# A change to a kernel

A Trainium2 kernel in raw Bass. Each change is traced through the code before it is run; then its result is given, and at the end why.

## The inputs

The reference program's inputs, by name, type and shape:

~~~text
x: float32 [16, 64, 256]
ctx_2048: float32 [16, 64, 256]
mask_BxSxS2_ff0: float32 [16, 64, 64]
g_xattn: float32 [2]
g_ffn: float32 [2]
L0_xattn_Wq: float32 [256, 256]
L0_xattn_bq: float32 [256]
L0_xattn_Wk: float32 [256, 256]
L0_xattn_bk: float32 [256]
L0_xattn_Wv: float32 [256, 256]
L0_xattn_bv: float32 [256]
L0_ffn_w_gate: float32 [1024, 256]
L0_ffn_w_up: float32 [1024, 256]
L0_ffn_w_down: float32 [256, 1024]
L0_ffn_ln_weight: float32 [1024]
L1_xattn_ln_w: float32 [256]
L1_xattn_ln_b: float32 [256]
L1_xattn_wq: float32 [2048, 256]
L1_xattn_wq_scale: float32 []
L1_xattn_q_in_scale: float32 [256]
L1_xattn_wqx: float32 [2048, 256]
L1_xattn_wqx_scale: float32 []
L1_xattn_qx_in_scale: float32 [256]
L1_xattn_wk: float32 [1024, 256]
L1_xattn_wk_scale: float32 []
L1_xattn_k_in_scale: float32 [256]
L1_xattn_wv: float32 [1024, 256]
L1_xattn_wv_scale: float32 []
L1_xattn_v_in_scale: float32 [256]
L1_xattn_w_kv_x: float32 [2048, 256]
L1_xattn_qln_w: float32 [128]
L1_xattn_qln_b: float32 [128]
L1_xattn_kln_w: float32 [128]
L1_xattn_kln_b: float32 [128]
L1_xattn_qxln_w: float32 [128]
L1_xattn_qxln_b: float32 [128]
L1_xattn_kxln_w: float32 [128]
L1_xattn_kxln_b: float32 [128]
L1_xattn_wproj: float32 [256, 4096]
L1_xattn_proj_w_scale: float32 []
L1_xattn_proj_in_scale: float32 []
L1_xattn_proj_smooth: float32 [4096]
L1_ffn_W1: float32 [7, 256, 256]
L1_ffn_Wg: float32 [7, 256, 256]
L1_ffn_W2: float32 [7, 256, 256]
L1_ffn_Ws1: float32 [256, 256]
L1_ffn_Wsg: float32 [256, 256]
L1_ffn_Ws2: float32 [256, 256]
L1_ffn_gate_w: float32 [256, 7]
L1_ffn_gate_b: float32 [7]
L1_ffn_biases: float32 [7]
~~~

## The kernel

This version passes the check below. Parts that the changes do not touch are left out, as marked.

~~~python
from contextlib import ExitStack, contextmanager
from itertools import islice
import concourse.bass as bass
from concourse import mybir
F32 = mybir.dt.float32
F32R = mybir.dt.float32r
BF16 = mybir.dt.bfloat16
U16 = mybir.dt.uint16
ALU = mybir.AluOpType
ACT = mybir.ActivationFunctionType
AX = mybir.AxisListType
P = 128
# ... lines 13 to 23 left out
FP8_LEAST = 1.5 * 2.0 ** -6
FP8_SHIFT = 2.0 ** 20
# ... lines 26 to 39 left out
def flamingo_program(nc, t):
    ctx = ExitStack()
    with ctx:
# ... lines 43 to 53 left out
        with ExitStack() as right, ExitStack() as left:
# ... lines 55 to 62 left out
            with phase_semaphores(nc) as take:
                over_context.begin(left, take)
                gqa_pass(nc, t, k, over_tokens, following=over_context)
# ... lines 66 to 129 left out
class Ternary:
# ... lines 131 to 136 left out
    def begin(self, c, take):
# ... lines 138 to 143 left out
        self.inverse_done, self.scaled, self.clipped = take("tern_inverse_done"), take("tern_scaled"), take("tern_clipped")
# ... lines 145 to 148 left out
    def on_scalar(self, act, n):
        act.wait_ge(self.loaded[n], 16)
        self.nc.scalar.activation(self.values[n][:], self.raw[n][:], ACT.Abs, accum_out=self.colsum[:, n:n + 1]).then_inc(self.colsum_done, 1)
# ... lines 152 to 162 left out
    def clipping(self, dve, n):
        dve.wait_ge(self.scaled, n + 1)
        self.nc.vector.tensor_scalar(self.raw[n][:], self.raw[n][:], -1.0, MAGIC, ALU.max, ALU.add).then_inc(self.clipped, 1)
    def rounding(self, dve, n):
        dve.wait_ge(self.clipped, n + 1)
# ... lines 168 to 173 left out
class PassWeights:
    CH = 512
# ... lines 176 to 270 left out
    def scale(self, dve):
        V = self.nc.vector
# ... lines 273 to 280 left out
        V, s = self.nc.vector, self.sums[:, n % self.STAGES, :]
# ... lines 282 to 293 left out
    def on_vector(self):
        yield self.scale
# ... lines 296 to 300 left out
    def high(self, act, n):
        kind, at = self.kinds[n][0], self.slot(n)
        if kind in "qk":
            act.wait_ge(self.centred, self.centred_count(n))
        self.arrived(act, n)
        if kind == "p":
            last = self.nc.scalar.activation(self.p_hi[:, 4 * at:4 * at + 4, :].rearrange("p h f -> p (h f)"), self.stage[n % self.STAGES][:], ACT.Copy)
        else:
            for c_ in range(KT):
                last = self.nc.scalar.activation(self.w_hi[at][:, c_, :], self.stage[n % self.STAGES][:, c_ * self.CH:(c_ + 1) * self.CH],
                                                 ACT.Copy, scale=self.sc[:, "qkv".index(kind), c_:c_ + 1])
        last.then_inc(self.hi_done, 1)
    def on_scalar(self):
        yield lambda act: act.wait_ge(self.scales, 4 if self.cross else 6)
        for n in range(len(self.kinds)):
            if self.split[n]:
                yield lambda act, n=n: self.high(act, n)
# ... lines 318 to 535 left out
def bitnet(nc, t, k, tern, weights):
    with phase_semaphores(nc) as take, ExitStack() as c:
# ... lines 538 to 652 left out
        def _(act):
            steps = weights.on_scalar()
            for s in range(GROUPS):
# ... lines 656 to 664 left out
                for n in range(2 * ST):
# ... lines 666 to 669 left out
                    nc.scalar.activation(silu[:, n % 2, :], gp[n % 2][:], ACT.Silu, scale=dg[:, j:j + 1]).then_inc(q["silu_done"], 1)
# ... lines 671 to 720 left out
def quantize_tokens(nc, t, k):
    with phase_semaphores(nc) as take, ExitStack() as c:
# ... lines 723 to 726 left out
        N = ST * P
# ... lines 728 to 731 left out
        yb, kb, big = sb("yb", [P, 4, N], BF16), sb("kb", [P, 4, N], BF16), sb("big", [P, 4, N])
        ln1, ln2 = LayerNorm(nc, c, take, "n_ln1", k), LayerNorm(nc, c, take, "n_ln2", k)
        tp = [c.enter_context(nc.psum_tensor(f"n_tp{i}", [P, N], F32)) for i in range(GROUPS * KT)]
        q = {n: sem(n) for n in ("loaded", "inv_done", "normed", "normed2", "turned", "lnT_done", "y_done", "clipped", "abs_done",
                                 "k_done", "big_done", "xq_done")}
# ... lines 737 to 744 left out
        def _(pool):
            def subtract(u):
                s, w = u // W, u % W
                pool.wait_ge(q["big_done"], u + 1)
                nc.gpsimd.tensor_tensor(k["xq"][:, w // KT, w % KT, s * N:(s + 1) * N], big[:, u % 4, :], kb[:, u % 4, :],
# ... lines 750 to 759 left out
        def _(dve):
# ... lines 761 to 766 left out
            def round_two(u0):
                two = (u0, u0 + 1)
                for u in two:
                    dve.wait_ge(q["y_done"], u + 1)
                    V.tensor_scalar(yb[:, u % 4, :], yb[:, u % 4, :], FP8_MAX, -FP8_MAX, ALU.min, ALU.max).then_inc(q["clipped"], 1)
                for u in two:
                    if u >= 4:
                        dve.wait_ge(q["xq_done"], u - 3)
                    dve.wait_ge(q["clipped"], u + 1)
                    V.tensor_scalar(kb[:, u % 4, :].bitcast(U16), yb[:, u % 4, :].bitcast(U16), 0x7FFF, None,
                                    ALU.bitwise_and).then_inc(q["abs_done"], 1)
                for u in two:
                    dve.wait_ge(q["abs_done"], u + 1)
                    V.tensor_scalar(kb[:, u % 4, :], kb[:, u % 4, :], FP8_LEAST, FP8_SHIFT, ALU.max, ALU.mult).then_inc(q["k_done"], 1)
                for u in two:
                    dve.wait_ge(q["k_done"], u + 1)
                    V.tensor_tensor(big[:, u % 4, :], yb[:, u % 4, :], kb[:, u % 4, :], ALU.add).then_inc(q["big_done"], 1)
# ... lines 784 to 793 left out
        def _(act):
            def turned(s):
                act.wait_ge(q["turned"], s + 1)
                for c_ in range(KT):
                    nc.scalar.activation(lnT[:, s, c_, :], tp[s * KT + c_][:], ACT.Identity, bias=lb[:, c_:c_ + 1],
                                         scale=lw[:, c_:c_ + 1]).then_inc(q["lnT_done"], 1)
            def over_scale(u):
# ... lines 801 to 804 left out
                nc.scalar.activation(yb[:, u % 4, :], lnT[:, s, w % KT, :], ACT.Copy, scale=inv[:, w:w + 1]).then_inc(q["y_done"], 1)
# ... lines 806 to 821 left out
def gqa_pass(nc, t, k, weights, following=None):
    cross = weights.cross
    L = "x2" if cross else "c2"
    with phase_semaphores(nc) as take, ExitStack() as c:
# ... lines 826 to 831 left out
        CH = 512
# ... lines 833 to 850 left out
        yb, kb, big = sb("yb", [P, 2, 2 * CH], BF16), sb("kb", [P, 2, 2 * CH], BF16), sb("big", [P, 2, 2 * CH])
# ... lines 852 to 860 left out
        names = ("ctx_loaded", "xqc_done", "ctxc_done", "qkv_done", "turned", "sc_done", "pt_done", "pv_done", "y_done", "sq_done", "tev_done",
                 "vev_done", "exp_done", "ptev_done", "ss_done", "qn_done", "max_done", "sub_done", "sum_done", "rec_done",
                 "pn_done", "q1_done", "clipped", "abs_done", "k_done", "big_done", "cat_done", "x_done", "ve_done", "rs_done")
# ... lines 864 to 874 left out
        with nc.Block() as block:
            @block.sync
            def _(sp):
# ... lines 878 to 884 left out
                if following:
                    following.load_small(sp, t)
                    sp.wait_ge(q["qkv_done"], TILES * NC)
                    following.load(sp, t, range(NN))
                    following.load_rest(sp, t)
            @block.gpsimd
            def _(pool):
# ... lines 892 to 910 left out
                def fp8(n, h):
# ... lines 912 to 914 left out
                    G.tensor_tensor(cat[:, h].rearrange("p h (b s) -> p b h s", b=2), big[:, h, :].rearrange("p (b h s) -> p b h s", b=2, s=SEQ),
                                    kb[:, h, :].rearrange("p (b h s) -> p b h s", b=2, s=SEQ), ALU.subtract).then_inc(q["cat_done"], 1)
# ... lines 917 to 921 left out
                    copy_context(0, 0)
                    copy_context(1, 1)
                    for i in range(NN):
                        rstd(n, i, first)
                    if cross:
                        pool.wait_ge(q["ctx_loaded"], 32)
                def both(n, par, first):
                    prepare = cross and first
                    rstd(n + 1, 0, False)
                    rstd(n + 1, 1, False)
                    if not (isinstance(n, int) and n == TILES - 2):
                        copy_tile(n + 2, par, True)
                        copy_context(n + 2, par)
                    normalise(n, 0)
                    if prepare:
                        weights.low_output(pool, NN)
                    rstd(n + 1, 2, False)
                    rstd(n + 1, 3, False)
                    normalise(n, 1)
                    if prepare:
                        weights.low_output(pool, NN + 1)
                    rstd(n + 1, 4, False)
                    rstd(n + 1, 5, False)
                    fp8(n, 0)
                    if prepare:
                        weights.low_output(pool, NN + 2)
                    fp8(n, 1)
                    if prepare:
                        weights.low_output(pool, NN + 3)
                def alone(n, par):
                    def centre(*chunks):
                        for m in chunks if following else ():
                            following.centre(pool, m)
                    normalise(n, 0)
                    centre(0)
                    normalise(n, 1)
                    centre(1, 2)
                    fp8(n, 0)
                    centre(3, 4)
                    fp8(n, 1)
                    centre(5)
                run(pool, ahead, both, alone, lambda n: None)
            @block.vector
            def _(dve):
                V = nc.vector
                def sums(n, i):
                    dve.wait_ge(q["sq_done"], n * NN + i + 1)
                    V.tensor_reduce(ss[:, i % 2, :], sq[:, i % 2, :].rearrange("p (h d) -> p h d", d=D), AX.X, ALU.add).then_inc(q["ss_done"], 1)
                    dve.wait_ge(q["ss_done"], n * NN + i + 1)
                    V.tensor_scalar(ve[:, i % 2, :], ss[:, i % 2, :], 1.0 / D, LN_EPS, ALU.mult, ALU.add).then_inc(q["ve_done"], 1)
                def scale(n, i, first):
                    dve.wait_ge(q["rs_done"], n * NN + i + 1)
                    if not (first and i < 2):
                        dve.wait_ge(q["turned"], n * NN + i - 1)
                    V.tensor_tensor(qn[:, i % 2, :].rearrange("p (h d) -> p h d", d=D), proj[PROJ_BANK[i]][:].rearrange("p (h d) -> p h d", d=D),
                                    bcast(rs[:, i % 2, :], 2, D), ALU.mult).then_inc(q["qn_done"], 1)
                def less_max(n, h, first):
                    dve.wait_ge(q["sc_done"], n * 2 + h + 1)
                    s3 = sp_[:].rearrange("p (g s) -> p g s", s=SEQ)
                    V.tensor_reduce(mx[:, h, :], s3, AX.X, ALU.max).then_inc(q["max_done"], 1)
                    dve.wait_ge(q["max_done"], n * 2 + h + 1)
                    if not first:
                        dve.wait_ge(q["pt_done"], n * 2 + h - 1)
                    V.tensor_tensor(ex[:, h, :].rearrange("p (g s) -> p g s", s=SEQ), s3, bcast(mx[:, h, :], 2, SEQ),
                                    ALU.subtract).then_inc(q["sub_done"], 1)
                def total(n, h, first):
                    e3 = ex[:, h, :].rearrange("p (g s) -> p g s", s=SEQ)
                    dve.wait_ge(q["exp_done"], n * 2 + h + 1)
                    V.tensor_reduce(sm[:, h, :], e3, AX.X, ALU.add).then_inc(q["sum_done"], 1)
                    dve.wait_ge(q["sum_done"], n * 2 + h + 1)
                    if not first:
                        dve.wait_ge(q["pn_done"], n * 2 + h - 1)
                    V.reciprocal(rc[:, h, :], sm[:, h, :]).then_inc(q["rec_done"], 1)
                def unload(n, h, first):
                    dve.wait_ge(q["pv_done"], n * 2 + h + 1)
                    if not first:
                        dve.wait_ge(q["big_done"], n * 2 + h - 1)
                    V.tensor_tensor(yb[:, h, :].rearrange("p (b h s) -> p b h s", b=2, s=SEQ),
                                    op[:].rearrange("p b (h s) -> p b h s", s=SEQ),
                                    bcast(bcast(ismooth[:, 2 * GH * h:2 * GH * (h + 1)], 1, 2), 3, SEQ), ALU.mult).then_inc(q["q1_done"], 1)
# ... lines 1002 to 1013 stand in the diff
                    tile = k["x"][:].rearrange("p n e -> p (n e)")[:, bass.ds(n * E, E)]
                    dve.wait_ge(q["y_done"], n + 1)
                    V.scalar_tensor_tensor(tile, proj[OUT_BANK][:, 0:E], coef[:, 1:2], tile, ALU.mult, ALU.add).then_inc(q["x_done"], 1)
                def ahead(n, par, first):
                    for i in range(0, NN, 2):
                        sums(n, i)
                        sums(n, i + 1)
                        scale(n, i, first)
                        scale(n, i + 1, first)
                def both(n, par, first):
                    m = n + 1
                    less_max(n, 0, first)
                    sums(m, 0)
                    sums(m, 1)
                    less_max(n, 1, first)
                    scale(m, 0, False)
                    total(n, 0, first)
                    scale(m, 1, False)
                    total(n, 1, first)
                    if not first:
                        add_x(n - 1)
                    sums(m, 2)
                    sums(m, 3)
                    scale(m, 2, False)
                    sums(m, 4)
                    scale(m, 3, False)
                    unload(n, 0, first)
                    sums(m, 5)
                    scale(m, 4, False)
                    rounding(n, 0, first)
# ... lines 1044 to 1049 stand in the diff
                            {"scale": following.scale, "mean": following.mean, "low": following.low}[step](dve, *m)
                    less_max(n, 0, False)
                    prepare(("scale",))
                    total(n, 0, False)
                    less_max(n, 1, False)
                    prepare(("mean", 0))
                    total(n, 1, False)
                    add_x(n - 1)
# ... lines 1058 to 1066 stand in the diff
            def _(act):
                A = nc.scalar
                def square(n, i, first):
                    act.wait_ge(q["qkv_done"], n * NC + i + 1)
                    if not (first and i < 2):
                        act.wait_ge(q["ss_done"], n * NN + i - 1)
                    A.activation(sq[:, i % 2, :], proj[PROJ_BANK[i]][:], ACT.Square).then_inc(q["sq_done"], 1)
                def keep_qk(n, i, par):
                    act.wait_ge(q["turned"], n * NN + i + 1)
                    kind, at = CHUNKS[i]
                    w, at = (0, 4 * at) if kind == "q" else (2, HEADS + 4 * at)
                    A.activation(qkT[:, par, at:at + 4, :], turns[TURN_BANK[i]][:].rearrange("p (h m) -> p h m", h=4), ACT.Identity,
                                 bias=lnp[:, w + 1:w + 2], scale=lnp[:, w:w + 1]).then_inc(q["tev_done"], 1)
                def keep_v(n, i, par):
                    act.wait_ge(q["qkv_done"], n * NC + NN + i + 1)
                    A.activation(v[:, par, i * CH:(i + 1) * CH], proj[PROJ_BANK[NN + i]][:], ACT.Copy).then_inc(q["vev_done"], 1)
                def exponent(n, h):
                    act.wait_ge(q["sub_done"], n * 2 + h + 1)
                    A.activation(ex[:, h, :], ex[:, h, :], ACT.Exp, scale=D ** -0.5).then_inc(q["exp_done"], 1)
# ... lines 1086 to 1091 stand in the diff
                    for i in range(2, NN):
                        keep_qk(n, i - 2, par)
                        square(n, i, first)
                    keep_v(n, 0, par)
                    keep_qk(n, NN - 2, par)
                    keep_v(n, 1, par)
                    keep_qk(n, NN - 1, par)
                def both(n, par, first):
                    m, mp = n + 1, 1 - par
                    prepare = cross and first
                    square(m, 0, False)
                    exponent(n, 0)
                    square(m, 1, False)
                    exponent(n, 1)
                    if prepare:
                        weights.high(act, NN)
                    square(m, 2, False)
                    keep_qk(m, 0, mp)
                    if prepare:
                        weights.high(act, NN + 1)
                    square(m, 3, False)
                    keep_pT(n, 0)
                    if prepare:
                        weights.high(act, NN + 2)
                    square(m, 4, False)
                    keep_qk(m, 1, mp)
                    square(m, 5, False)
                    keep_pT(n, 1)
                    keep_v(m, 0, mp)
                    keep_qk(m, 2, mp)
                    keep_qk(m, 3, mp)
                    if prepare:
# ... lines 1124 to 1138 stand in the diff
                run(act, ahead, both, alone, lambda n: None)
            @block.tensor
            def _(pe):
                T = nc.tensor
                def project(n, i, par, first):
                    if i == 0:
                        pe.wait_ge(q["xqc_done"], n + 1)
                        if cross:
                            pe.wait_ge(q["ctxc_done"], n + 1)
                    if cross and first and i == NN:
                        pe.wait_ge(weights.rest_loaded, 16 * NK)
                    if i == 0 and not first:
                        pe.wait_ge(q["qn_done"], n * NN)
                    if i == 1 and not first:
                        pe.wait_ge(q["vev_done"], n * NK - 1)
                    if i in (2, 3):
                        pe.wait_ge(q["qn_done"], n * NN + i - 1)
                    if i == 4 and not first and not (isinstance(n, int) and n == 1):
                        pe.wait_ge(q["x_done"], n - 1)
                    if i > 4:
                        pe.wait_ge(q["qn_done"], n * NN + i - 2)
                    bank = proj[PROJ_BANK[i]][:]
                    kind, at = CHUNKS[i]
                    if kind == "q" or not cross:
                        v_, at = {"q": (0, at), "k": (1, NQ + at), "v": (2, NN + at)}[kind]
                        for c_ in range(KT):
                            for part in range(2):
                                last = T.matmul(bank, xqc[:, par, v_ * KT + c_, :], (w_hi, w_lo)[part][at][:, c_, :],
                                                start=c_ == 0 and part == 0, stop=c_ == KT - 1 and part == 1)
                    else:
                        at += 0 if kind == "k" else NK
                        for c_ in range(KT):
                            last = T.matmul(bank, ctxc[:, par, c_, :], w_ctx[:, at, c_, :], start=c_ == 0, stop=c_ == KT - 1)
                    last.then_inc(q["qkv_done"], 1)
                def turn(n, i, first):
                    pe.wait_ge(q["qn_done"], n * NN + i + 1)
                    if i == 0 and not first:
                        pe.wait_ge(q["tev_done"], n * NN - 1)
                    if i in (1, 3):
                        pe.wait_ge(q["tev_done"], n * NN + i)
                    if i == 2 and not first:
                        pe.wait_ge(q["ptev_done"], n * 2 - 1)
                    if i == 4:
                        pe.wait_ge(q["tev_done"], n * NN + 2)
                        if not first:
                            pe.wait_ge(q["ptev_done"], n * 2)
                    if i == 5:
                        pe.wait_ge(q["tev_done"], n * NN + 4)
                    bank = turns[TURN_BANK[i]]
                    for h in range(4):
                        out = bank[:, h * P:(h + 1) * P]
                        if CHUNKS[i][0] == "q":
                            out = bank[:].rearrange("p (g b h s) -> p g h b s", g=2, b=2, h=2)[:, h // 2, h % 2]
                        last = T.transpose(out, qn[:, i % 2, h * D:(h + 1) * D], k["ident"][:])
                    last.then_inc(q["turned"], 1)
                def scores(n, h, par, first):
                    pe.wait_ge(q["tev_done"], n * NN + (h + 1) * NN // 2)
                    if not (first and h == 0):
                        pe.wait_ge(q["sub_done"], n * 2 + h)
                    for g in range(GH):
                        kv = h * GH + g
                        for b in range(2):
                            rows = slice(b * SEQ, (b + 1) * SEQ)
                            last = T.matmul(sp_[:, (g * 2 + b) * SEQ:(g * 2 + b + 1) * SEQ], qkT[:, par, 2 * kv + b, :],
                                            qkT[:, par, HEADS + kv, rows], start=True, stop=True)
                    last.then_inc(q["sc_done"], 1)
                def turn_p(n, h, alone):
                    pe.wait_ge(q["pn_done"], n * 2 + h + 1)
                    if h == 0 or alone:
                        pe.wait_ge(q["tev_done"], n * NN + NN)
                    else:
                        pe.wait_ge(q["tev_done"], n * NN + NN + 2)
                    for g in range(GH):
                        last = T.transpose(turns[PROBS_BANK[h]][:, g * P:(g + 1) * P], ex[:, h, g * P:(g + 1) * P], k["ident"][:])
                    last.then_inc(q["pt_done"], 1)
                def attend(n, h, par, first):
                    pe.wait_ge(q["ptev_done"], n * 2 + h + 1)
                    pe.wait_ge(q["vev_done"], n * NK + NK)
                    if not (first and h == 0):
                        pe.wait_ge(q["q1_done"], n * 2 + h)
                    for g in range(GH):
                        kv = h * GH + g
# ... lines 1221 to 1225 left out
                def output(n):
                    if cross and isinstance(n, int) and n == 0:
                        weights.ready(pe, NN + 3)
                    pe.wait_ge(q["cat_done"], n * 2 + 2)
# ... lines 1230 to 1274 left out
def moe(nc, t, k):
    with phase_semaphores(nc) as take, ExitStack() as c:
# ... lines 1277 to 1282 left out
        N, NE, X = ST * P, EXPERTS + 1, EXPERTS
# ... lines 1284 to 1570 left out
~~~

## The check

Each version is built for the chip and then run in the instruction-level simulator with its race detector on. The run must end, and the outputs must be finite and agree with the reference within bounds. A version can fail by a data race, a semaphore race, a deadlock, NaN or inf, wrong values, a read of memory that it has not written, or a refusal by the build. The simulator fills memory that was never written with NaN and refuses most reads of bytes that still belong to an earlier tile.

## Change 1, to the kernel above

~~~diff
--- before.py
+++ after.py
@@ -1002,12 +1002,9 @@
                 def rounding(n, h, first):
                     dve.wait_ge(q["q1_done"], n * 2 + h + 1)
                     V.tensor_scalar(yb[:, h, :], yb[:, h, :], FP8_MAX, -FP8_MAX, ALU.min, ALU.max).then_inc(q["clipped"], 1)
-                    if not first:
-                        dve.wait_ge(q["cat_done"], n * 2 + h - 1)
-                    dve.wait_ge(q["clipped"], n * 2 + h + 1)
-                    V.tensor_scalar(kb[:, h, :].bitcast(U16), yb[:, h, :].bitcast(U16), 0x7FFF, None, ALU.bitwise_and).then_inc(q["abs_done"], 1)
+                def lift(n, h):
                     dve.wait_ge(q["abs_done"], n * 2 + h + 1)
-                    V.tensor_scalar(kb[:, h, :], kb[:, h, :], FP8_LEAST, FP8_SHIFT, ALU.max, ALU.mult).then_inc(q["k_done"], 1)
+                    V.tensor_scalar(kb[:, h, :], kb[:, h, :], FP8_LEAST * FP8_SHIFT, None, ALU.max).then_inc(q["k_done"], 1)
                     dve.wait_ge(q["k_done"], n * 2 + h + 1)
                     V.tensor_tensor(big[:, h, :], yb[:, h, :], kb[:, h, :], ALU.add).then_inc(q["big_done"], 1)
                 def add_x(n):
@@ -1044,6 +1041,8 @@
                     scale(m, 5, False)
                     unload(n, 1, first)
                     rounding(n, 1, first)
+                    lift(n, 0)
+                    lift(n, 1)
                 def alone(n, par):
                     def prepare(*steps):
                         for step, *m in steps if following else ():
@@ -1058,9 +1057,11 @@
                     prepare(("mean", 1), ("mean", 2))
                     unload(n, 0, False)
                     rounding(n, 0, False)
+                    lift(n, 0)
                     prepare(("low", 1), ("mean", 3), ("low", 2), ("mean", 4))
                     unload(n, 1, False)
                     rounding(n, 1, False)
+                    lift(n, 1)
                     prepare(("mean", 5), ("low", 4), ("low", 5))
                 run(dve, ahead, both, alone, add_x)
             @block.scalar
@@ -1086,6 +1087,11 @@
                 def keep_pT(n, h):
                     act.wait_ge(q["pt_done"], n * 2 + h + 1)
                     A.activation(pT[:, h], turns[PROBS_BANK[h]][:].rearrange("p (g m) -> p g m", g=GH), ACT.Copy).then_inc(q["ptev_done"], 1)
+                def magnitude(n, h, first):
+                    act.wait_ge(q["clipped"], n * 2 + h + 1)
+                    if not first:
+                        act.wait_ge(q["cat_done"], n * 2 + h - 1)
+                    A.activation(kb[:, h, :], yb[:, h, :], ACT.Abs, scale=FP8_SHIFT).then_inc(q["abs_done"], 1)
                 def ahead(n, par, first):
                     square(n, 0, first)
                     square(n, 1, first)
@@ -1124,15 +1130,19 @@
                         weights.high(act, NN + 3)
                     keep_v(m, 1, mp)
                     keep_qk(m, 4, mp)
+                    magnitude(n, 0, first)
                     keep_qk(m, 5, mp)
+                    magnitude(n, 1, first)
                 def alone(n, par):
                     exponent(n, 0)
                     exponent(n, 1)
                     keep_pT(n, 0)
+                    magnitude(n, 0, False)
                     if following:
                         act.wait_ge(following.scales, 4)
                         following.high(act, 1)
                     keep_pT(n, 1)
+                    magnitude(n, 1, False)
                     if following:
                         for m in (2, 4, 5):
                             following.high(act, m)
~~~

### Trace

1. The diff, hunk by hunk.
- Hunk 1: DVE `rounding` keeps only the clip of `yb[:, h]`. Its `cat_done` wait, its `clipped` wait and the `bitwise_and` go. A new `lift(n, h)` waits `abs_done`, does one `max` on `kb`, then adds into `big`.
- Hunk 2: DVE `both` calls `lift(n, 0)` and `lift(n, 1)` last.
- Hunk 3: DVE `alone` calls each `lift` right after its `rounding`.
- Hunk 4: ACT gains `magnitude`: it waits `clipped` and `cat_done`, writes `kb[:, h]` as `Abs(yb * FP8_SHIFT)`, and increments `abs_done`.
- Hunk 5: ACT `both` calls `magnitude(n, 0)` before `keep_qk(m, 5)` and `magnitude(n, 1)` after it. ACT `alone` calls `magnitude(n, 0)` after `keep_pT(n, 0)` and `magnitude(n, 1)` after `keep_pT(n, 1)`, ahead of `for m in (2, 4, 5): following.high(act, m)`.

2. Arithmetic. Formerly `kb` was max(|y|, 1.5·2^-6)·2^20. Now it is max(|y|·2^20, FP8_LEAST·FP8_SHIFT), where the constant is 1.5·2^14. Scaling by a power of two is exact in bf16 at these magnitudes, so the two agree. `ACT.Abs` is already used in `Ternary.on_scalar`, and the Trainium skill's page "ScalarE: Activation LUTs" lists abs among the filler functions present in every set and gives the form func(scale·in + bias). `yb` and `kb` are SBUF bf16 tensors with matching shapes `[P, 1024]`. The operands are legal and the values are the same.

3. Do the removed waits still have a successor? Take tile n = 1, h = 0.
- `kb[:, 0]` was last read by the GpSimd subtract of (0, 0), which brings `cat_done` to 1. `magnitude(1, 0, False)` waits for 2 + 0 - 1 = 1 before writing.
- `big[:, 0]` is read by the same subtract. `lift(1, 0)` waits `abs_done` ≥ 3, which ACT raises after its `cat_done` wait, so the order is transitive.
- `yb[:, 0]` is rewritten by `unload(1, 0)` after `big_done` ≥ 1. That add followed `abs_done` ≥ 1, so ACT's read of `yb` is finished as well.
- `lift` reads `yb` through `abs_done`, after ACT's `clipped` ≥ 3. The clip is therefore complete.
For the first tile, `first` skips the `cat_done` wait, and nothing has used `kb` yet. No data race comes from the transfer.

4. Semaphore counts. `abs_done` is now incremented only by ACT, in the order (n, 0), (n, 1), and `lift` waits 2n + 1 and 2n + 2. `clipped`, `k_done` and `big_done` keep one incrementing engine and the same sequence. No wait can be met by a different increment.

5. Can `both` block? ACT `magnitude(n, 0)` needs DVE `rounding(n, 0)`, which follows `scale(m, 4)` and `unload(n, 0)`.
- `unload(n, 0)` needs `pv_done`, and `attend` needs `ptev_done` 2n + 1, from `keep_pT(n, 0)`, earlier on ACT.
- `sums(m, 5)` needs `square(m, 5)`, also earlier on ACT.
- `keep_qk(m, 5)` sits between the two magnitudes and needs `scale(m, 5)`. That stands after `rounding(n, 0)` and before `unload(n, 1)` on DVE, and waits for nothing from `magnitude`.
- `lift(n, 0)` comes after `rounding(n, 1)`, so `clipped` 2n + 2 is reached without ACT's second magnitude.
The order of PE's calls is left out. By the printed waits, `output(n)` needs `cat_done` 2n + 2, which now also needs `turn(m, 5)`, through `keep_qk(m, 5)`. The clip of (n, 1) already came after `scale(m, 5)`, so the natural PE order suffices. No cycle is visible here.

6. `alone` with `following` set. `flamingo_program` calls `gqa_pass(nc, t, k, over_tokens, following=over_context)`, so the first pass reaches it. The two queues, in order:
- DVE: ..., `unload(n, 0)`, `rounding(n, 0)`, `lift(n, 0)`, `prepare(("low", 1), ("mean", 3), ("low", 2), ("mean", 4))`, `unload(n, 1)`, `rounding(n, 1)`, `lift(n, 1)`, `prepare(("mean", 5), ("low", 4), ("low", 5))`.
- ACT: `exponent` twice, `keep_pT(n, 0)`, `magnitude(n, 0)`, `high(act, 1)`, `keep_pT(n, 1)`, `magnitude(n, 1)`, then `high` of 2, 4, 5.

First crossing: `lift(n, 0)` waits for `magnitude(n, 0)`, which waits for `rounding(n, 0)`, just ahead of it on DVE. Next, `low(1)` can follow `high(1)`, which is behind `magnitude(n, 0)` only. `high(1)` may wait for `centred`: GpSimd's `centre(1, 2)` follows `normalise(n, 1)`, which rests on `total(n, 1)` and the means 1 and 2, all earlier on DVE. This part runs.

7. Second crossing: does `("low", 2)` need `high(2)`? `high` writes `w_hi[at]` and ends with `last.then_inc(self.hi_done, 1)`. The low half of a split weight is what remains after the high half, and PE multiplies by `(w_hi, w_lo)[part]`. The low steps on DVE are 1, 2, 4, 5, exactly the chunks that ACT gives to `high`. The body of `low` is left out, so its wait line cannot be quoted, but a remainder has to read `w_hi` of chunk 2 and hence wait for its `hi_done`.

With that wait the cycle is:
- DVE stands in `low(2)` until ACT performs `high(act, 2)`.
- `high(act, 2)` is behind `magnitude(n, 1)` on ACT's queue, held by `act.wait_ge(q["clipped"], n * 2 + 1 + 1)`.
- `clipped` 2n + 2 comes from `rounding(n, 1)`, behind `low(2)` on DVE's queue.

The skill's page "PSUM — Partial Sum Buffer" states that the ScalarE and VectorE queues are strict FIFO, so neither engine steps over its blocked instruction. Before the change ACT reached `high(2)` after `keep_pT(n, 1)`, whose `pt_done` depends on `pn_done`, and no clip stood in the way.

8. Could another route raise the needed counts? `clipped` is incremented only in `rounding`, and the last tile's second half is its final increment. `hi_done` for chunk 2 comes only from `high`, and in this pass ACT's only calls on `following` are 1, then 2, 4, 5. With `high(1)` done, chunk 2 is the next to be counted, and nothing else counts it. The hang closes whatever the timing. The remaining calls, `mean` 3 and 4 and `centre` 3 to 5, sit behind or beside it and do not release it.

9. Weighing. The values agree, the moved waits cover `kb`, `big` and `yb`, and `both` shows no cycle. In `alone` of the first pass, ACT is expected to stop at `magnitude(n, 1)` and DVE at `low(2)`, each waiting for the other, on every schedule. The one reservation is the unseen body of `low`. The forecast is a deadlock.

Verdict before the run: it deadlocks (chance of passing: 7 in 100).

### Result

The version deadlocked.

~~~text
DeadlockException: Deadlock detected!
simulate(): machine quiescent with 10 timeline(s) still parked — deadlock:
  Core 0: DVE waits for ACT, ACT waits for DVE.
  The program has branches, so an instruction said to be still to come may never run.
  Core 0: DVE is stuck at I-2389 (TensorScalarPtr, kernel.py:290): x_hi_done (Sem109) is 1 and must be >= 2. ACT I-2807 (Activation, kernel.py:310) would add 1, but comes 4 instructions after I-2802, where ACT is stuck; 6 more instructions would add to it.
  Core 0: ACT is stuck at I-2802 (EventSemaphore, just before kernel.py:1094): c2_clipped (Sem135) is 15 and must be >= 16. DVE I-2399 (TensorScalarPtr, kernel.py:1004) would add 1, but comes 6 instructions after I-2389, where DVE is stuck.
  Core 0: PL is stuck at I-1807 (TensorTensor, kernel.py:322): x_wmean_done (Sem107) is 4 and must be >= 5. DVE I-2394 (TensorScalarPtr, kernel.py:285) would add 1, but comes 3 instructions after I-2389, where DVE is stuck; 1 more instruction would add to it.
  Core 0: PE is stuck at I-3857 (EventSemaphore, just before kernel.py:1243): c2_cat_done (Sem139) is 15 and must be >= 16. PL I-1810 (TensorTensor, kernel.py:915)
~~~

## Trying a fix

Step 7 found it: DVE lacks `x_hi_done` 2 (it is 1), the increment of `high(act, 2)`; ACT lacks `c2_clipped` 16 (it is 15), from `rounding(n, 1)`. A repair must put chunk 2's `high` ahead of `magnitude(n, 1, False)`; chunk 5's centring follows `fp8(n, 1)`, so it stays behind.

~~~diff
--- before.py
+++ after.py
@@ -1143,7 +1143,9 @@
                         following.high(act, 1)
                     keep_pT(n, 1)
+                    if following:
+                        following.high(act, 2)
                     magnitude(n, 1, False)
                     if following:
-                        for m in (2, 4, 5):
+                        for m in (4, 5):
                             following.high(act, m)
                 run(act, ahead, both, alone, lambda n: None)
~~~

`high(act, 2)` needs `centre(1, 2)`, whose `mean` steps stand before `low` 2 on DVE and which needs no second clip. DVE then reaches `rounding(n, 1)` and frees `magnitude(n, 1, False)`. The order of `hi_done` stays 1, 2, 4, 5. The remaining risk is the cross pass, which has not run yet: `fp8(n, 0)` there now waits behind ACT's `weights.high` of `NN + 3`, whose stage buffer likely depends only on earlier releases. That risk is small. Chance of passing: 89 in 100.

The patched version passed the check.

The run confirms that the patch cures the fault, and that the cross pass runs too; the patched version was not run on a chip. The transfer to ACT stays. Given up is `magnitude(n, 1, False)` directly behind `keep_pT(n, 1)`. The cause's "must put chunk 2's `high` ahead" is too strong: `("low", 2)` could likely move behind `rounding(n, 1, False)` on DVE instead. The stage buffer remark guesses at left-out lines.

## Why change 1 failed

In-order queues decide the case: a wait added to an engine's queue also holds everything behind it, whatever the other engine needs from there. The rule comes from the skill's PSUM page. The passing kernel had no ACT wait on `clipped`, so `high(2)` stood directly behind `keep_pT(n, 1)`. A chip would hang too: the waits are unsatisfiable in queue order.

The trace in hindsight. The forecast was right. Step 7 decided it, and inferred the wait in `low` from left-out lines; the message settles it. Two slips do not affect the outcome.

Step 6 lists ACT's queue without `act.wait_ge(following.scales, 4)`, which stands between `magnitude(n, 0)` and `high(1)`. Its "behind `magnitude(n, 0)` only" holds as between the two magnitudes, and `high(1)` did run, as `x_hi_done` 1 shows.

Step 8 places "`mean` 3 and 4" "behind or beside" the block. `("mean", 3)` precedes `("low", 2)` and had run: `x_wmean_done` is 4, for means 0 to 3. Of these two, only mean 4 is behind. PL waits for the fifth mean, which is likely the wait of `centre(4)`, so `centre(3)` had likely been issued as well.

Step 5 left the order of PE's calls open. The failing run stopped in `alone`, past every `both` of that pass, and the patched version ran the cross pass as well, so `both` did not block in either.

To carry over. When work moves to another in-order engine and adds a wait there, list what stands behind that wait on the new queue, and check whether the engine that must satisfy it needs any of those items first, directly or through a third engine, including work for the next phase interleaved in the last tile.
